# A change to a kernel

A Trainium2 kernel in raw Bass. Each change is traced through the code before it is run; then its result is given, and at the end why.

## The inputs

The reference program's inputs, by name, type and shape:

~~~text
x: float32 [2, 1024, 256]
ctx_1024: float32 [2, 77, 256]
mask_Bx1xSxS2_bk1: bool [2, 1, 1024, 77]
mask_Bx1xSxS2_ik1: int32 [2, 1, 1024, 77]
mask_BxSxS2_ik1: int32 [2, 1024, 77]
mask_BxS2_bf1: bool [2, 77]
L0_xattn_Wq: float32 [256, 256]
L0_xattn_bq: float32 [256]
L0_xattn_Wk: float32 [256, 256]
L0_xattn_bk: float32 [256]
L0_xattn_Wv: float32 [256, 256]
L0_xattn_bv: float32 [256]
L0_xattn_Wo: float32 [256, 256]
L0_xattn_bo: float32 [256]
L0_ffn_gate_w: float32 [8, 256]
L0_ffn_gate_b: float32 [8]
L0_ffn_expert_w: float32 [8, 256, 256]
L0_ffn_expert_b: float32 [8, 256]
L1_xattn_wq: float32 [256, 256]
L1_xattn_wk: float32 [256, 256]
L1_xattn_wv: float32 [256, 256]
L1_xattn_wo: float32 [256, 256]
L1_xattn_bo: float32 [256]
L1_ffn_rhs: float32 [256, 256]
L2_xattn_gamma: float32 [256]
L2_xattn_beta: float32 [256]
L2_ffn_gate_weight: float32 [8, 256]
L2_ffn_e_score_correction_bias: float32 [8]
L2_ffn_gate_proj: float32 [8, 128, 256]
L2_ffn_up_proj: float32 [8, 128, 256]
L2_ffn_down_proj: float32 [8, 256, 128]
L3_xattn_Wq: float32 [256, 1024]
L3_xattn_Wk: float32 [256, 256]
L3_xattn_Wv: float32 [256, 256]
L3_xattn_Wo: float32 [1024, 256]
L3_xattn_rel_pos_bias: float32 [16, 768]
L3_ffn_router_w: float32 [256, 8]
L3_ffn_router_b: float32 [8]
L3_ffn_w1: float32 [8, 256, 1024]
L3_ffn_b1: float32 [8, 1024]
L3_ffn_w2: float32 [8, 1024, 256]
L3_ffn_b2: float32 [8, 256]
L3_ffn_ow1: float32 [256, 1024]
L3_ffn_ob1: float32 [1024]
L3_ffn_ow2: float32 [1024, 256]
L3_ffn_ob2: float32 [256]
~~~

## The kernel

This version passes the check below. Parts that the changes do not touch are left out, as marked.

~~~python
import numpy as np
import concourse.bass as bass
from concourse import mybir
from contextlib import ExitStack
F32 = mybir.dt.float32
F32R = mybir.dt.float32r
BF16 = mybir.dt.bfloat16
I32 = mybir.dt.int32
U8 = mybir.dt.uint8
ALU = mybir.AluOpType
ACT = mybir.ActivationFunctionType
AX = mybir.AxisListType
P = 128
NT = 16
TB = 8
D = 256
CL = 77
HC = 8 * CL
QC = 4 * CL
NEG = -float(2 ** 50)
MAGIC = 12582912.0
NJ = 23
CAP = 320
OVER = 2048 - CAP
NS3 = 8 * CAP + OVER
NE3 = 8
# ... lines 27 to 40 left out
class Token:
    __slots__ = ("sem", "v", "t")
    def __init__(self):
        self.sem, self.v, self.t = None, None, None
class Past:
    def __init__(self, tok):
        self.tok = tok
    @property
    def v(self):
        return self.tok.v
    t = 0.0
class Steps:
# ... lines 53 to 58 stand in the diff
class Clock:
    W = 4096 / 1.2
# ... lines 61 to 66 left out
    def run(self, t, cost, act):
        while cost > 0:
            self.at(t)
            left = max((self.k + 1) * self.W - t, 0.01)
            rate = 1.0 if self.fast else 2.0
            part = min(left, cost * rate)
            self.busy += part * act / cost
            act -= act * (part / rate) / cost
            cost -= part / rate
            t += part
            if cost < 1e-6:
                break
        return t
class Lane:
    def __init__(self, sem, box):
        self.sem, self.n, self.prog, self.seen, self.box = sem, 0, [], {}, box
        self.t, self.clock = 0.0, None
    def wait(self, *toks):
        for k in toks:
            if k is None:
                continue
            if isinstance(k, list):
# ... lines 89 to 97 stand in the diff
    def own(self):
        self.n += 1
        return self.sem, self.n, 1
# ... lines 101 to 130 stand in the diff
    def get(self):
        while not self.q:
            yield
        return self.q.pop(0)
    def free(self, i, *toks):
        self.q.append((i, list(toks)))
    def after(self, *toks):
# ... lines 138 to 146 stand in the diff
            return ctx.enter_context(nc.sbuf_tensor("s_" + name, shape, dt))
        def under(name, cols, skip=0, dt=F32R):
# ... lines 149 to 151 left out
        def sem(name):
            return ctx.enter_context(nc.semaphore("q_" + name))
        box = Steps()
        PE, AC, DV, PO, SP = (Lane(sem(n), box) for n in ("pe", "act", "dve", "pool", "sp"))
        PE.clock = Clock()
        ps = ctx.enter_context(nc.psum_tensor("ps", [P, 8, 512], F32))
        X = sb("X", [P, NT, D])
        XN = sb("XN", [P, NT, D])
        XNT = sb("XNT", [P, 2, 2, 512])
        KS0 = under("KS0", 2464)
        KQ = sb("KQ", [P, 2464])
        PB = sb("PB", [P, 3, 640])
# ... lines 164 to 193 left out
        VAUG = sb("VAUG", [P, 2, 16, 17])
        LG = sb("LG", [P, 2, 8, 8])
        RT = sb("RT", [P, 2, 12, 64])
        RV = sb("RV", [P, 2, 24, 8])
        SLOT = sb("SLOT", [P, 2, 2, 8], I32)
        EIDF = sb("EIDF", [P, 2, 24])
# ... lines 200 to 206 stand in the diff
        IDX = sb("IDX", [P, 8, 16], I32)
        ST = sb("ST", [P, 4, 24])
# ... lines 209 to 220 left out
        OB = sb("OB", [P, P], BF16)
        MB = sb("MB", [P, 2, 84], BF16)
        RSQ = sb("RSQ", [P, 2, 256], BF16)
# ... lines 224 to 237 left out
        T = {}
        counts = {}
        dsem = {}
        def arrives(key):
            if key not in dsem:
                dsem[key] = sem("d_" + key)
            def counter():
                counts[key] = counts.get(key, 0) + 16
                return dsem[key], counts[key], 16
            return counter
        def dma(lane, key, o, i, cost=480.0):
            n = 4
            for st, c in o.ap:
                n *= c
            return lane.put(cost, lambda e: e.dma_start(o, i), arrives(key), lambda t: box.moved(t, n))
# ... lines 253 to 257 left out
        def need(*key):
            key = key if len(key) > 1 else key[0]
            while key not in T:
                yield
            return T[key]
        def needs(keys):
            out_ = []
# ... lines 265 to 330 left out
        rXS, rXST, rYB, rHB, rHT = Ring(2), Ring(2), Ring(3), Ring(2), Ring(2)
        def bank(g, cols=512, parts=P, off=0):
# ... lines 333 to 339 stand in the diff
            PE.quiet(cost, f)
# ... lines 341 to 350 stand in the diff
            cost = 65 + n / 0.96 + (0 if isinstance(s1, float) else 62)
            return DV.do(cost, lambda e: e.tensor_scalar(o, a, s1, s2, op0=op0, op1=op1)) if op1 is not None else \
                DV.do(cost, lambda e: e.tensor_scalar(o, a, s1, None, op0=op0))
        def stt(o, a, s, b_, op0, op1, n):
            return DV.do(65 + n / 0.96 + (0 if isinstance(s, float) else 62), lambda e: e.scalar_tensor_tensor(o, a, s, b_, op0=op0, op1=op1))
        def red(o, a, op, n, negate=False):
            return DV.do(65 + n / 0.96, lambda e: e.tensor_reduce(o, a, axis=AX.X, op=op, negate=negate))
# ... lines 358 to 364 stand in the diff
            return PO.do(150 + 2.5 * n / 1.2, lambda e: e.tensor_tensor(o, a, b_, op=op))
        ZSRC = XST[:, :, :, :].rearrange("p a b c -> p (a b c)")
        ONF = HB[0:33, 0, 0, :]
        def consts():
            fills = [(ONF, 1.0), (VAUG[0:CL, :, :, 16:17], 1.0), (PB[:, :, HC:640], 0.0), (OB[:, :], 1.0), (ZROW, 0.0),
                     (CN[0:CL, :, D:D + 1], 1.0), (MB[:, :, :], 0.0), (MB3[:, :, :], 0.0), (BASE[:, 0, 0:8], 0.0), (BASE[:, 0, 8:9], float(8 * CAP)), (BR[:, :].bitcast(F32), 0.0)]
            for k, (o, v) in enumerate(fills):
                f = PO.do(1400 if k == 10 else 200, lambda e, o=o, v=v: e.memset(o, v))
                PO.wait(f)
# ... lines 374 to 391 left out
        def zeros():
            for b in range(2):
                old = []
                for t in range(8 * b, 8 * b + 8):
                    old += yield from need("p0", t)
                for r in (rGA, rXS, rXST, rYB, rHB, rHT):
                    r.after(old)
                PO.wait(old)
            z = PO.do(400, lambda e: e.memset(ZSRC[:, 0:D], 0.0))
            SP.wait(z)
            for k in range(2):
                T["zero", k] = dma(SP, f"z{k}", xs_d[k].rearrange("(p r) d -> p (r d)", p=P), bc(ZSRC[:, 0:1], [[0, NJ], [1, D]]))
            none = ZSRC[:, D:D + P].bitcast(I32)
            z = PO.do(300, lambda e: e.memset(none, NOROW))
            SP.wait(z)
            whole = NR3 // P * P
            dma(SP, "z2", tok3_d[0:whole, :].rearrange("(p r) d -> p (r d)", p=P), bc(none[:, 0:1], [[0, NR3 // P], [1, P]]))
            T["zero", 2] = dma(SP, "z2", tok3_d[whole:, :], none[0:NR3 - whole, :])
            rXST.after(T["zero", 0], T["zero", 1], T["zero", 2])
            yield
        def ln4(src, toks, dst, wfree):
# ... lines 413 to 446 left out
            AC.wait(wfree, k)
# ... lines 448 to 465 left out
        def xn_turn(b, c, k):
# ... lines 467 to 469 left out
            for i in range(2):
# ... lines 471 to 475 left out
                AC.wait(fr, p)
# ... lines 477 to 483 left out
        def kv01(l, b):
# ... lines 485 to 498 left out
            rest, held = PB[:, e, 0:QC], PB[:, e, QC:HC].bitcast(F32R)
            if l == 0:
# ... lines 501 to 503 left out
                AC.wait(a)
# ... lines 505 to 507 left out
            else:
                AC.wait(p, ef)
# ... lines 510 to 526 left out
            AC.wait(p, T.get(("va", b)), T["fill"])
# ... lines 528 to 546 left out
        def lnq01(l, b, c):
# ... lines 548 to 553 left out
            for h in range(2):
# ... lines 555 to 558 left out
                AC.wait(p, fr)
                for j in range(2):
                    own = slice(64 * j, 64 * j + 64)
                    o, i = QS[q][own, 2 * h + j, :], ps[own, 4 + g, :]
                    if l == 0:
                        AC.wait(T["vec"])
# ... lines 565 to 569 left out
                for j in range(2):
                    own, other = slice(64 * j, 64 * j + 64), slice(64 - 64 * j, 128 - 64 * j)
# ... lines 572 to 581 left out
        def softmax(sl, mask):
# ... lines 583 to 593 left out
            AC.wait(a)
# ... lines 595 to 597 left out
        def turn(e, tok):
            u, uf = yield from rPT.get()
            g, gf = yield from gen.get()
            PE.wait(gf, tok)
            for j in range(4):
                p = tr(bank(g, 128, off=128 * j), PB[:, e, 128 * j:128 * j + 128], mark=j == 3)
            AC.wait(uf, p)
# ... lines 605 to 611 left out
            AC.wait(uf, p)
# ... lines 613 to 617 left out
        def att01(l, t, h):
# ... lines 619 to 632 left out
            sl, sf = yield from sco.get()
# ... lines 634 to 642 left out
            e, tok = yield from softmax(sl, p)
# ... lines 644 to 664 left out
        def tail01(l, t):
# ... lines 666 to 674 left out
            AC.wait(p, uf)
# ... lines 676 to 692 left out
        def first_max(v, oh, tmp, m, n, idx, tok, g=8):
            DV.wait(tok)
# ... lines 695 to 714 left out
        def logits(b, c, layer, wi, bias):
            k = yield from xn_chunk(b, c, layer)
            s, done, pt = yield from xn_turn(b, c, k)
            g, gf = yield from gen.get()
            PE.wait(gf, done, T["cst2"])
            for i in range(4):
                for k in range(2):
                    p = mm(bank(g, 8, off=8 * i), XNT[:, s, k, 128 * i:128 * i + 128], GW[:, wi, k, :], k == 0, k == 1, 8, mark=i + k == 4)
            rXNT.free(s, p)
            xfree[b, c] = pt
            DV.wait(p, T.get(("lgfree", b)), T["cst2"])
            o = LG[:, b, 4 * c:4 * c + 4, :]
            src = bank(g, 32).rearrange("p (t e) -> p t e", e=8)
            if bias is None:
                a = vcopy(o, src, 32)
            else:
                a = tt(o, src, bc(GB[:, bias:bias + 1], [[0, 4], [1, 8]]), ALU.add, 32)
            gen.free(g, a)
            T["lg", layer, b, c] = a
            yield
        def all_logits(b, layer):
            return [(yield from need("lg", layer, b, 0)), (yield from need("lg", layer, b, 1))]
        def dispatch(b, layer, oh1, oh2, tok):
            DV.wait(tok, T.get(("mbfree", b)), T["fill2"])
# ... lines 739 to 761 left out
            first = RV[:, b, 9, :]
# ... lines 763 to 780 left out
            sl = vcopy(SLOT[:, b, :, :], sf, 16)
            t3 = XST_E(b)
            a = tt(t3, bc(end[0:1, :], [[0, NJ], [1, 8]]), cst(C_END, [[8, NJ], [1, 8]], 1), ALU.is_le, NJ * 8)
            DV.wait(a)
            yield
            a = red(EIDF[0:1, b, 0:NJ], t3, ALU.add, NJ * 8)
            DV.wait(a, T.get(("eidfree", b)))
# ... lines 788 to 794 stand in the diff
                    sc = scatter(f"sc{b}", xs_d[b], XN[:, 8 * b + t, :], SLOT[:, b, k, t:t + 1])
                yield
            T["xs", layer, b] = sc
# ... lines 798 to 806 left out
        def weights0():
            raw = R2[:, 0:4096]
            d = dma(SP, "ew", raw.rearrange("p (k n) -> p k n", k=2), I["ew"].rearrange("(k p) n -> p k n", p=P))
            T["eb"] = dma(SP, "eb", EB, I["eb"])
            yield
            for b in range(2):
                AC.wait((yield from need("bvuse", b)))
            AC.wait(d, (yield from need("br", 0)), (yield from need("mk", 0)), (yield from need("ub")), (yield from need("ones")))
            for k in range(2):
                for j in range(4):
                    part = slice(2048 * k + 512 * j, 2048 * k + 512 * j + 512)
                    a = act(EWH[k][j], raw[:, part], ACT.Copy, 512)
                    yield
                    DV.wait(a)
                    a = tt(EWL[:, part], raw[:, part], EWH[k][j].bitcast(F32), ALU.subtract, 512)
                    yield
            DV.wait(T["cst2"])
            h = vcopy(GWR[:, :, 0:8], GW[:, 0], 16)
            DV.wait(h)
            T["ew"] = [a, tt(GWR[:, :, 8:16], GW[:, 0], GWR[:, :, 0:8].bitcast(F32), ALU.subtract, 16)]
            yield
        def gates0(b, c):
# ... lines 829 to 833 left out
            for i in range(2):
# ... lines 835 to 839 left out
                AC.wait(fr, p)
# ... lines 841 to 853 left out
            for i in range(4):
                own = slice(128 * i, 128 * i + 128)
# ... lines 856 to 875 left out
            AC.wait(d)
# ... lines 877 to 894 left out
        def prod0(t):
# ... lines 896 to 903 left out
            AC.wait(p, uf)
# ... lines 905 to 915 left out
            own = slice(128 * i, 128 * i + 128)
# ... lines 917 to 938 left out
        def route2(b):
# ... lines 940 to 942 left out
            AC.wait(lg)
# ... lines 944 to 994 left out
        regs = {}
        def expert(layer, b, j):
# ... lines 997 to 1006 left out
            PE.wait(eid, [Past(k) for k in rf])
# ... lines 1008 to 1012 left out
            AC.wait(p, uf)
# ... lines 1014 to 1028 left out
            AC.wait(p, hf)
# ... lines 1030 to 1042 left out
            AC.wait(p, tf)
# ... lines 1044 to 1054 left out
            if j % 2:
                AC.wait(p, yf)
# ... lines 1057 to 1073 left out
        def combine(layer, b, t):
# ... lines 1075 to 1080 left out
            PO.wait(sf, ys)
# ... lines 1082 to 1097 left out
        def rhs_quant():
# ... lines 1099 to 1116 left out
            for k in range(2):
# ... lines 1118 to 1121 left out
                AC.wait(p)
# ... lines 1123 to 1134 left out
            AC.wait(p)
# ... lines 1136 to 1142 left out
        def quant(b, c):
# ... lines 1144 to 1167 left out
            for i in range(4):
# ... lines 1169 to 1174 left out
                AC.wait(p, uf)
# ... lines 1176 to 1195 left out
        def att2(b, c):
# ... lines 1197 to 1213 left out
            AC.wait(a, ef)
# ... lines 1215 to 1225 left out
            AC.wait(p, uf)
# ... lines 1227 to 1231 left out
            for i in range(4):
                g, gf = yield from gen.get()
                PE.wait(gf, a, T["fill2"], T["cst2"])
# ... lines 1235 to 1243 left out
            for i in range(4):
                PO.wait(T["xn", 4, b, c], T["cst2"])
# ... lines 1246 to 1262 left out
        def prep3():
# ... lines 1264 to 1286 left out
            for b in range(2):
# ... lines 1288 to 1313 left out
                AC.wait(p, z1)
# ... lines 1315 to 1340 left out
                for h in range(2):
                    for j in range(5):
# ... lines 1343 to 1347 left out
                        AC.wait(p, used)
# ... lines 1349 to 1359 left out
        def ln3(b, c):
            k = yield from xn_chunk(b, c, 6)
            s, done, pt = yield from xn_turn(b, c, k)
            xfree[b, c] = pt
            T["q3", b, c] = (s, done)
            T["q3use", b, c] = []
        def att3(t, h):
# ... lines 1367 to 1373 left out
            if h == 0:
                rb, rf = yield from rRB.get()
                SP.wait(rf, T["prep3"])
# ... lines 1377 to 1397 left out
            PO.wait(a)
# ... lines 1399 to 1405 left out
            AC.wait(p, wf)
# ... lines 1407 to 1409 left out
            sl, sf = yield from sco.get()
# ... lines 1411 to 1433 left out
            AC.wait(a, rf)
# ... lines 1435 to 1442 left out
            PO.wait(a)
# ... lines 1444 to 1448 left out
            PE.wait(gf, toks, T["vwo", b])
            for j in range(5):
# ... lines 1451 to 1456 stand in the diff
            DV.wait(p, T.get(("x65", t)))
            a = tt(X[:, t, :], X[:, t, :], bank(g, D), ALU.add, D)
# ... lines 1459 to 1464 left out
        def keep3(b, c):
            t0 = 8 * b + 4 * c
            rows = x7_d[P * t0:P * t0 + 512, :].rearrange("(t p) d -> p t d", p=P)
            k = yield from need("xn", 7, b, c)
            xs = []
            for t in range(t0, t0 + 4):
                xs.append((yield from need("x", 7, t)))
            SP.wait(xs)
            dma(SP, f"x7{b}", rows[:, :, D:2 * D], X[:, t0:t0 + 4, :])
            SP.wait(k)
            T["x7", b, c] = dma(SP, f"x7{b}", rows[:, :, 0:D], XN[:, t0:t0 + 4, :])
            yield
        def prefix(out_, mask, n, tok):
            PE.wait(tok, T["ub"], T["fill2"])
# ... lines 1479 to 1483 left out
        def route3(b, c):
            k = 2 * b + c
            lg = yield from need("lg", 7, b, c)
            own = slice(32 * c, 32 * c + 32)
# ... lines 1488 to 1527 left out
            if k == 1:
                full, first, more = (FULL[:, j, :] for j in range(3))
# ... lines 1530 to 1554 left out
                x = ts(full, full, 128.0, None, ALU.mult, None, 8)
                y = ts(more, first, 128.0, float(NS3), ALU.mult, ALU.add, 8)
                DV.wait(x, y)
                yield
# ... lines 1559 to 1567 stand in the diff
            oh = RT[:, b, 0, own].rearrange("p (t e) -> p t e", e=8)
            for j in range(3 if b == 0 else 2):
                x = tt(RT[:, b, 3 + j, own].rearrange("p (t e) -> p t e", e=8), oh, bc(FULL[:, j, 0:1], [[0, n], [1, 8]]), ALU.mult, 8 * n)
# ... lines 1571 to 1589 left out
            DV.wait(x, T.get(("slotfree", b)))
            yield
# ... lines 1592 to 1603 stand in the diff
            if c == 1:
                T["slots3", b] = sc
            T["xn7use", b, c] = a
        XS3 = [ATT[:, :, :].rearrange("p a d -> p (a d)"), OT[:, :, :, :].rearrange("p a k n -> p (a k n)")] + [KQ[:, 512 * k:512 * k + 512] for k in range(4)]
        CNF = CN[:, :, :].rearrange("p b d -> p (b d)")
        XT3 = [v.rearrange("p (k n) -> p k n", k=2) for v in [CNF[:, 256 * k:256 * k + 256] for k in range(2)] + [XNT[:, a, k, 256 * j:256 * j + 256] for a in range(2) for k in range(2) for j in range(2)]]
        HT3 = [r[:, o:o + 1024].rearrange("p (m n) -> p m n", m=8) for r, o in ((R2, 4096), (R2, 5120), (R3, 0), (R3, 1024), (R4, 0), (R4, 1024))]
        FW = [R2[:, 0:4096], FWB[:, :], R1[:, 0:4096], R1[:, 4096:8192], XN[:, :, :].rearrange("p t d -> p (t d)")]
        rXS3, rXT3, rHT3, wide, rB2, rIDX = Ring(2), Ring(2), Ring(2), Ring(4), Ring(2), Ring(8)
        def chunks_of(x, early):
            if early:
                return [(x, P * x, NS3 + P * x, P, True)]
            n = CAP if x < 8 else OVER
            return [(x, c, CAP * x + c, min(P, n - c), False) for c in range(0, n, P)]
        order3 = (0, 1, 8, 2, 3, 4, 5, 6, 7)
        slot3 = dict(zip(order3, (2, 3, 4, 0, 1, 2, 3, 0, 1)))
        over = chunks_of(8, False)
        late3 = chunks_of(0, False) + chunks_of(1, False)
# ... lines 1622 to 1624 left out
        def weights3(x, early):
# ... lines 1626 to 1655 left out
            if early:
# ... lines 1657 to 1660 left out
                b1 = B1E[:, x % 2, :]
                SP.wait(fr)
                dyn(f"fw{s}", b1, lambda: I["b1"][:, bass.ds(regs["x", x], 1), :].rearrange("p o m -> p (o m)"), P * 8)
            else:
                def of(name):
                    return I[name][x:x + 1] if x < 8 else I["o" + name].unsqueeze(0)
                b1 = B1[:, x, :]
            SP.wait(fr, qf, T["va", 0], T["va", 1])
# ... lines 1669 to 1680 left out
        def dyn(key, o, i, n):
            return SP.put(480.0, lambda e: e.dma_start(o, i()), arrives(key), lambda t: box.moved(t, 4 * n))
        def load_eide(e, x):
# ... lines 1684 to 1691 stand in the diff
                    DV.wait((yield from need("rsquse", b)))
                PE.wait(DV.do(200, lambda e: e.memset(Z3, 0.0)))
                rXS3.after(*(yield from needs([("w1use", t) for t in range(NT)])))
# ... lines 1695 to 1711 stand in the diff
                    for h in range(2):
                        use.append((yield from need("vwouse", t, h)))
                rXS3.q += [(i, use) for i in range(2, 6)]
                lg = yield from needs([("lg", 7, b, c) for b in range(2) for c in range(2)])
                rXT3.q += [(i, lg) for i in range(2, 10)]
                rHT3.q += [(i, use) for i in range(2, 6)]
# ... lines 1718 to 1737 stand in the diff
            SP.wait(jf, [T["slots3", b] for b in range(1 if early else 2)])
            d = dma(SP, f"ix{j}", IDX[0:n, j, :], tok3_d[r0:r0 + n, 0:16])
# ... lines 1740 to 1742 left out
            PO.wait(sf, d, [T["x7", b, h] for b in range(1 if early else 2) for h in range(2)])
# ... lines 1744 to 1755 stand in the diff
            v, vf = yield from rHT3.get()
            ht = []
            ring, first = (gen, 4) if early else (wide, 0)
            for q in range(2):
                g, gf = yield from ring.get()
# ... lines 1761 to 1775 stand in the diff
            rXT3.free(u, p)
            g, gf = yield from gen.get()
            PE.wait(gf, ht)
            fns = [lambda e, m=m, g=g: e.matmul(bank(g, D, n), HT3[v][:, m, 0:n], w2[:, m, :], start=m == 0, stop=False) for m in range(8)]
            fns.append(lambda e, g=g: e.matmul(bank(g, D, n), ONES[:, 0:n], br, start=False, stop=True))
            p = when(x, c, early, 8 * 427 + 107, bank(g, D, n), *fns)
            rHT3.free(v, p)
            each(("done3", x, early), len(chunks_of(x, early)), p)
# ... lines 1784 to 1803 stand in the diff
            T["cts"] = ts(CTS[:, :, :, :], CT[:, :, :, :], 1.0 / 16, None, ALU.mult, None, 308)
            for w, n in enumerate(("L1_wk", "L1_wv", "L1_wq", "L1_wo")):
                T["w1", w] = dma(SP, f"w1{w}", W1[:, w], I[n].rearrange("(k p) n -> p k n", p=P))
            d = dma(PO, "m1", MK[:, 1, :], I["m1T"], cost=1040)
            yield
            DV.wait(d)
            T["mk", 1] = ts(MK[:, 1, :], MK[:, 1, :], 0.0, NEG, ALU.is_equal, ALU.mult, 1024)
            yield
            yield from rhs_quant_after()
# ... lines 1813 to 1815 left out
        def loads2():
            use = []
            for b in range(2):
                for c in range(2):
                    use += yield from need("qdone", 0, b, c)
            PO.wait(use)
            d = dma(PO, "m2", MK[:, 0, :], I["m2T"], cost=1040)
            DV.wait(d)
            yield
            T["mk", 2] = ts(MK[:, 0, :], MK[:, 0, :], 0.0, NEG, ALU.is_equal, ALU.mult, 1024)
            yield
        def loads3():
            use = []
            for t in range(NT):
                use += yield from need("p0", t)
            SP.wait(use, (yield from need("rawfree")))
            dma(SP, "gu", GU, I["gu"].rearrange("(k p) e n -> p k e n", p=P))
            T["gu"] = dma(SP, "gu", DN, I["dn"].rearrange("e p n -> p e n"))
            yield
        def prep3_after():
            yield from need("rhs")
            SP.wait((yield from need("mk", 2)))
# ... lines 1838 to 1898 stand in the diff
        def begin(op):
            t = op[0].t
            for k in op[1]:
                if k.v is None:
                    return None
# ... lines 1904 to 1918 stand in the diff
            for a in list(active):
                if a[3]:
                    continue
                box.ops, box.held = [], a[4]
# ... lines 1923 to 1931 left out
            best = None
            for a in active:
                if not a[3]:
                    continue
# ... lines 1936 to 1942 stand in the diff
                ops = best[1][3]
                n = 1
                while n < len(ops) and ops[n][0] is ops[0][0] and not ops[n][1]:
# ... lines 1946 to 1956 stand in the diff
                SP.play(e)
            @block.gpsimd
            def _(e):
                PO.play(e)
            @block.scalar
            def _(e):
                AC.play(e)
            @block.vector
            def _(e):
                DV.play(e)
            @block.tensor
            def _(e):
# ... lines 1969 to 2040 left out
    I = {k: nc.dram_tensor(f"in_{k}_dram", v.shape, mybir.dt.from_np(v.dtype), kind="ExternalInput").ap() for k, v in L.items()}
# ... lines 2042 to 2045 left out
~~~

## The check

Each version is built for the chip and then run in the instruction-level simulator with its race detector on. The run must end, and the outputs must be finite and agree with the reference within bounds. A version can fail by a data race, a semaphore race, a deadlock, NaN or inf, wrong values, a read of memory that it has not written, or a refusal by the build. The simulator fills memory that was never written with NaN and refuses most reads of bytes that still belong to an earlier tile.

## Change 1, to the kernel above

~~~diff
--- before.py
+++ after.py
@@ -53,6 +53,7 @@
     def __init__(self):
         self.ops, self.held = [], {}
         self.bus = 0.0
+        self.regs = {}
     def moved(self, start, n):
         self.bus = max(self.bus, start + 1100.0) + n / 360
         return self.bus + 900.0
@@ -89,9 +90,9 @@
                 self.wait(*k)
                 continue
             self.box.held.setdefault(self, []).append(k)
-    def put(self, cost, fn, counter=None, late=0.0):
+    def put(self, cost, fn, counter=None, late=0.0, case=None):
         tok = Token() if counter is not None else None
-        self.box.ops.append((self, self.box.held.pop(self, []), cost, fn, counter, tok, late))
+        self.box.ops.append((self, self.box.held.pop(self, []), cost, fn, counter, tok, late, case))
         return tok
     def quiet(self, cost, fn):
         self.put(cost, fn)
@@ -101,30 +102,39 @@
     def do(self, cost, fn, late=120.0):
         return self.put(cost, fn, self.own, late)
     def commit(self, op):
-        _, waits, cost, fn, counter, tok, late = op
+        _, waits, cost, fn, counter, tok, late, case = op
         start = self.t
+        need = {}
         for k in waits:
             if isinstance(k, Past):
                 continue
             start = max(start, k.t)
             if self.seen.get(k.sem, 0) < k.v:
-                self.seen[k.sem] = k.v
-                self.prog.append((0, k.sem, k.v))
+                need[k.sem] = max(need.get(k.sem, 0), k.v)
+        if case is None:
+            self.seen.update(need)
         self.t = self.clock.run(start, *cost) if self.clock else start + cost
-        if counter is None:
-            self.prog.append((1, fn, None, 0))
-        else:
+        inc = 0
+        if counter is not None:
             tok.sem, tok.v, inc = counter()
             tok.t = late(self.t) if callable(late) else self.t + late
-            self.prog.append((1, fn, tok.sem, inc))
+        self.prog.append((list(need.items()), fn, tok and tok.sem, inc, case))
     def play(self, eng):
-        for kind, a, *b in self.prog:
-            if kind == 0:
-                eng.wait_ge(a, b[0])
-            else:
-                i = a(eng)
-                if b[0] is not None and i is not None:
-                    i.then_inc(b[0], b[1])
+        def run(waits, fn, sem, inc):
+            for w in waits:
+                eng.wait_ge(*w)
+            i = fn(eng)
+            if sem is not None and i is not None:
+                i.then_inc(sem, inc)
+        for waits, fn, sem, inc, case in self.prog:
+            if case is None:
+                run(waits, fn, sem, inc)
+                continue
+            a, b, other = case
+            with eng.If_lt(self.box.regs[a], self.box.regs[b]):
+                run(waits, fn, sem, inc)
+            with eng.Else():
+                run([], other, sem, inc)
 class Ring:
     def __init__(self, n):
         self.q = [(i, []) for i in range(n)]
@@ -138,9 +148,8 @@
         self.q = [(i, t + list(toks)) for i, t in self.q]
 def bc(ap, dims):
     return bass.AP(tensor=ap.tensor, offset=ap.offset, ap=[list(ap.ap[0])] + [list(d) for d in dims])
-TUNE = dict(w=((0, 6, 0), (9, 3, 5), (6, 4, 5), (0, 7, 0), (0, 4, 0)), prio=(1, 0, 2, 3, 4), pen=(100.0, 0.0, 0.0), spen=(0.0, 0.0, 0.0, 8000.0, 0.0), lead=(7, 6, 7),
-            like=(1.0, 0.7, 0.3, 0.2))
-def build_model(nc, I, out, last=8, tune=TUNE):
+TUNE = {'w': ((0, 6, 0), (12, 6, 10), (12, 6, 10), (0, 8, 0), (0, 3, 0)), 'prio': (1, 0, 2, 3, 4), 'lead': (4, 4, 4), 'like': (1.0, 0.7, 0.3, 0.2), 'pen': {('ffn3', 3): (4000.0,)}, 'gate': (16, 16, 16, 16, 16, 16, 16, 16)}
+def build_model(nc, I, out, tune=TUNE):
     ctx = ExitStack()
     with ctx:
         def sb(name, shape, dt=F32):
@@ -200,7 +209,7 @@
         EID = sb("EID", [P, 2, 24], I32)
         CNT3 = sb("CNT3", [1, 20], I32)
         BASE = sb("BASE", [P, 5, 9])
-        FULL = sb("FULL", [P, 3, 8])
+        FULL = sb("FULL", [P, 4, 8])
         EIDE = sb("EIDE", [1, NE3], I32)
         B1E = sb("B1E", [P, 2, 8])
         MB3 = sb("MB3", [P, 4, 45], BF16)
@@ -333,7 +342,7 @@
             return ps[0:parts, 4 + g, off:off + cols]
         def mm(o, l, r, start, stop, n, dt="f", mark=False, tp=None):
             array = {"f": 4, "r": 1, "b": 1}[dt] * n / 2.4
-            cost = max(array, {"f": 214.0, "r": 107.0, "b": 30.0}[dt]), array
+            cost = max(array * (1.15 if dt == "b" else 1.02), {"f": 214.0, "r": 107.0, "b": 115.0}[dt]), array
             f = lambda e: e.matmul(o, l, r, start=start, stop=stop)
             if mark:
                 return PE.do(cost, f, late=230.0)
@@ -341,10 +350,10 @@
         def tr(o, i, parts=P, mark=False):
             f = lambda e: e.transpose(o, i, IDN[0:parts, 0:parts])
             if mark:
-                return PE.do((107.0, 107.0), f, late=230.0)
-            PE.quiet((107.0, 107.0), f)
+                return PE.do((115.0, 107.0), f, late=230.0)
+            PE.quiet((115.0, 107.0), f)
         def act(o, i, fn, n, **kw):
-            return AC.do(50 + n / 1.2 + 45 * len(kw), lambda e: e.activation(o, i, fn, **kw))
+            return AC.do(50 + n / 1.2 + 45 * len(kw) + 140 * ("scale" in kw and not isinstance(kw["scale"], float)), lambda e: e.activation(o, i, fn, **kw))
         def tt(o, a, b_, op, n):
             return DV.do(65 + n / 0.96, lambda e: e.tensor_tensor(o, a, b_, op=op))
         def ts(o, a, s1, s2, op0, op1, n):
@@ -358,7 +367,7 @@
         def vcopy(o, a, n):
             return DV.do(65 + n / 0.96, lambda e: e.tensor_copy(o, a))
         def recip(o, a, n):
-            return DV.do(65 + 6.4 * n, lambda e: e.reciprocal(o, a))
+            return DV.do(90 + 6.4 * n, lambda e: e.reciprocal(o, a))
         def pts(o, a, s1, s2, op0, op1, n):
             return PO.do(200 + n / 1.2, lambda e: e.tensor_scalar(o, a, s1, s2, op0=op0, op1=op1))
         def ptt(o, a, b_, op, n):
@@ -788,7 +797,7 @@
             yield
             T["eid", layer, b] = ts(EID[0:1, b, 0:NJ], EIDF[0:1, b, 0:NJ], 7.0, None, ALU.min, None, NJ)
             yield
-            PO.wait(sl, T["zero", b], T.get(("xsfree", b)), T["xn", layer, b, 0], T["xn", layer, b, 1])
+            PO.wait(sl, (yield from need("zero", b)), T.get(("xsfree", b)), T["xn", layer, b, 0], T["xn", layer, b, 1])
             sc = []
             for t in range(8):
                 for k in range(2):
@@ -1451,6 +1460,7 @@
                 p = mm(bank(g, D), PT[:, u, 128 * j:128 * j + 128], VWO[:, b, h, j, :], j == 0, j == 4, D, mark=j == 4)
             rPT.free(u, p)
             T["vwouse", t, h] = p
+            T["at3", 2 * t + h] = True
             yield
             if h == 1:
                 yield from need("x65", t)
@@ -1559,9 +1569,10 @@
                 x = tt(first, cst(C_E320, [[1, 8]]), full, ALU.subtract, 8)
                 DV.wait(x)
                 yield
-                x = tt(more, more, first, ALU.subtract, 8)
+                T["full"] = x = tt(more, more, first, ALU.subtract, 8)
                 DV.wait(x)
                 yield
+            DV.wait((yield from need("full")))
             n = 8 if b == 0 else 4
             own, t0 = (slice(0, 64), 0) if b == 0 else (own, 4 * c)
             rn = lambda j: RV[:, b, j, t0:t0 + n]
@@ -1592,12 +1603,12 @@
             x = tt(SLOT[:, b, 0, t0:t0 + n], rn(4), rn(7 if b == 0 else 6), ALU.add, n)
             if k == 3:
                 DV.wait(e)
-                v = ts(FULL[:, 1, :], BASE[:, 4, 0:8], float(CAP), None, ALU.min, None, 8)
+                v = ts(FULL[:, 3, :], BASE[:, 4, 0:8], float(CAP), None, ALU.min, None, 8)
                 DV.wait(v)
-                tt(CNT3[0:1, 8:16], FULL[0:1, 1, :], FULL[0:1, 0, :], ALU.subtract, 8)
+                tt(CNT3[0:1, 8:16], FULL[0:1, 3, :], FULL[0:1, 0, :], ALU.subtract, 8)
                 T["cnt3", 1] = ts(CNT3[0:1, 16:17], BASE[0:1, 4, 8:9], -float(8 * CAP), None, ALU.add, None, 1)
             yield
-            PO.wait(x, T["zero", 2], T["cst2"])
+            PO.wait(x, (yield from need("zero", 2)), T["cst2"])
             for t in range(t0, t0 + n):
                 sc = scatter(f"sc{b}", tok3_d, CST[:, C_TOK + 8 * b + t:C_TOK + 8 * b + t + P].bitcast(I32), SLOT[:, b, 0, t:t + 1])
                 yield
@@ -1684,8 +1695,9 @@
             r = e.alloc_register(f"x{x}")
             e.reg_load(r, EIDE[0:1, x:x + 1])
             regs["x", x] = e.snap(r, min_val=0, max_val=7)
-        creg = {}
-        Z3 = RSQ[:, :, :].rearrange("p k n -> p (k n)")
+        creg = box.regs
+        cells = {}
+        Z3 = RSQ[:, 0, 0:2]
         def counts3(k):
             if k == 0:
                 for b in range(2):
@@ -1695,17 +1707,20 @@
                 rXT3.after(*(yield from needs([("x", 5, t) for t in range(NT)])))
                 rHT3.after(*(yield from needs([("guuse", b) for b in range(2)])))
             n = yield from need("cnt3", k)
-            PE.wait(n)
-            def load(e):
+            def load(lane, e):
                 for x in range(9 if k else 1):
-                    creg["n", x, k == 0] = e.alloc_register(f"n{k}{x}")
-                    e.reg_load(creg["n", x, k == 0], CNT3[0:1, 8 * k + x:8 * k + x + 1])
+                    creg[lane, "n", x, k == 0] = e.alloc_register(f"n{k}{x}")
+                    e.reg_load(creg[lane, "n", x, k == 0], CNT3[0:1, 8 * k + x:8 * k + x + 1])
                 if k == 0:
                     for c in range(0, OVER, P):
-                        creg["c", c] = e.alloc_register(f"c{c}")
-                        e.reg_mov(creg["c", c], c)
-            T["creg", k] = PE.put((4000.0, 0.0), load, lambda: (None, 0, 0))
-            yield
+                        creg[lane, "c", c] = e.alloc_register(f"c{c}")
+                        e.reg_mov(creg[lane, "c", c], c)
+            for lane in (PE, AC, DV):
+                lane.wait(n, T["va", 0], T["va", 1])
+                cost = 4000.0 if k else 2000.0
+                T["creg", k, lane] = Past(lane.put((cost, 0.0) if lane is PE else cost, lambda e, lane=lane: load(lane, e), lambda: (None, 0, 0)))
+                yield
+            T["creg", k] = True
             if k == 1:
                 use = []
                 for t in range(NT):
@@ -1718,20 +1733,36 @@
                 wide.after(use)
                 T["late3"] = True
                 yield
+        def likely(x, c, early):
+            return 1.0 - x / NE3 if early else tune["like"][3 if x == 8 else c // P]
+        def case_of(lane, x, c, early):
+            return (lane, "c", c), (lane, "n", 0 if early else x, early)
         def when(x, c, early, cost, o, *fns):
             def both(e):
-                with e.If_lt(creg["c", c], creg["n", 0 if early else x, early]):
+                a, b = case_of(PE, x, c, early)
+                with e.If_lt(creg[a], creg[b]):
                     for f in fns:
                         i = f(e)
                     i.then_inc(PE.sem, 1)
                 with e.Else():
-                    e.matmul(o, OB[:, 0:o.shape[0]], Z3[:, 0:o.shape[-1]], start=True, stop=True).then_inc(PE.sem, 1)
-            likely = 1.0 - x / NE3 if early else tune["like"][3 if x == 8 else c // P]
-            return PE.put((300.0 + cost * likely, cost * likely), both, PE.own, 230.0)
+                    e.matmul(o[:, 0:2], OB[:, 0:o.shape[0]], Z3, start=True, stop=True).then_inc(PE.sem, 1)
+            cost *= likely(x, c, early)
+            return PE.put((300.0 + cost, cost), both, PE.own, 230.0)
+        def some_of(lane, x, c, early, cost, *fns):
+            def all_(e):
+                for f in fns:
+                    i = f(e)
+                return i
+            idle = VAUG[0:1, 1 if lane is DV else 0, :, :].rearrange("p h d -> p (h d)")
+            cells[lane] = cells.get(lane, 0) + 1
+            o = idle[:, cells[lane]:cells[lane] + 1]
+            other = (lambda e: e.activation(o, idle[:, 0:1], ACT.Copy)) if lane is AC else (lambda e: e.tensor_copy(o, idle[:, 0:1]))
+            lane.wait(T["creg", 0 if early else 1, lane])
+            return lane.put(300.0 + cost * likely(x, c, early), all_, lane.own, 120.0, (*case_of(lane, x, c, early), other))
         def ffn3(x, c, r0, n, early):
             for b in range(1 if early else 2):
                 yield from need("slots3", b)
-            k = yield from need("creg", 0 if early else 1)
+            yield from need("creg", 0 if early else 1)
             if not early:
                 yield from need("late3")
             j, jf = yield from rIDX.get()
@@ -1744,12 +1775,14 @@
             rows = x7_d[0:TB * P if early else NT * P, :]
             d = gather(f"x3{s}", rows, XS3[s][0:n, :], idx, bounds_check=rows.shape[0] - 1, oob_is_err=False)
             yield
+            if early:
+                yield from need("at3", tune["gate"][x])
             u, uf = yield from rXT3.get()
             g, gf = yield from gen.get()
-            PE.wait(gf, d, Past(k))
+            PE.wait(gf, d, T["creg", 0 if early else 1, PE])
             p = when(x, c, early, 214, bank(g, 256), *[lambda e, h=h, g=g: e.transpose(bank(g, n, off=128 * h), XS3[s][0:n, 128 * h:128 * h + 128], IDN[0:n, 0:n]) for h in range(2)])
             AC.wait(p, uf)
-            xt = act(XT3[u][:, :, 0:n], bank(g, 256).rearrange("p (h n) -> p h n", h=2)[:, :, 0:n], ACT.Copy, 2 * n)
+            xt = some_of(AC, x, c, early, 50 + 2 * n / 1.2, lambda e, g=g: e.activation(XT3[u][:, :, 0:n], bank(g, 256).rearrange("p (h n) -> p h n", h=2)[:, :, 0:n], ACT.Copy))
             gen.free(g, xt)
             yield
             w1, w2, b1, br, fw = yield from need("fw", x, early)
@@ -1761,15 +1794,13 @@
                 o = ps[:, first + g, :]
                 PE.wait(gf, xt, fw)
                 p = when(x, c, early, 8 * max(4 * n / 2.4, 214), o, *[lambda e, m=m, k=k, o=o, q=q: e.matmul(o[:, 128 * m:128 * m + n], w1[:, k, 128 * (4 * q + m):128 * (4 * q + m) + 128], XT3[u][:, k, 0:n], start=k == 0, stop=k == 1) for m in range(4) for k in range(2)])
-                for m in range(4):
-                    i, bias = o[:, 128 * m:128 * m + n], b1[:, 4 * q + m:4 * q + m + 1]
-                    h = HT3[v][:, 4 * q + m, 0:n]
-                    if q == 0:
-                        AC.wait(p, vf)
-                        a = act(h, i, ACT.Relu, 180, bias=bias)
-                    else:
-                        DV.wait(p, vf)
-                        a = ts(h, i, bias, 0.0, ALU.add, ALU.max, n)
+                io = [(HT3[v][:, 4 * q + m, 0:n], o[:, 128 * m:128 * m + n], b1[:, 4 * q + m:4 * q + m + 1]) for m in range(4)]
+                if q == 0:
+                    AC.wait(p, vf)
+                    a = some_of(AC, x, c, early, 980, *[lambda e, k=k: e.activation(k[0], k[1], ACT.Relu, bias=k[2]) for k in io])
+                else:
+                    DV.wait(p, vf)
+                    a = some_of(DV, x, c, early, 1040, *[lambda e, k=k: e.tensor_scalar(k[0], k[1], k[2], 0.0, op0=ALU.add, op1=ALU.max) for k in io])
                 ring.free(g, a)
                 ht.append(a)
                 yield
@@ -1784,20 +1815,15 @@
             yield
             y = XS3[s][0:n, D:2 * D]
             DV.wait(p, d)
-            a = tt(y, y, bank(g, D, n), ALU.add, D)
+            a = some_of(DV, x, c, early, 332, lambda e, g=g: e.tensor_tensor(y, y, bank(g, D, n), op=ALU.add))
             gen.free(g, a)
             yield
-            PO.wait(a)
+            PO.wait(a, d)
             d = scatter(f"o3{s}", out_rows, y, idx, bounds_check=NT * P - 1, oob_is_err=False)
             rXS3.free(s, d)
             rIDX.free(j, d)
             yield
         out_rows = out.rearrange("t p d -> (t p) d")
-        def store(t):
-            a = yield from need("x", last, t)
-            SP.wait(a)
-            T["out", t] = dma(SP, "out", out[t], X[:, t, :])
-            yield
         def loads():
             yield from need("kx", 0, 1)
             DV.wait(T["cst"])
@@ -1838,61 +1864,44 @@
             yield from prep3()
         def stream(b):
             out_ = []
-            def attention(l, f, n, c):
+            def add(cls, name, task):
+                out_.append((cls, name, task))
+            def attention(name, l, c):
                 for t in range(8 * b + 4 * c, 8 * b + 4 * c + 4):
-                    out_.extend((2, f(*l, t, h)) for h in range(2))
-                    if n is not None:
-                        out_.append((2, n(*l, t)))
-            def experts(layer):
-                out_.extend((0, expert(layer, b, j)) for j in range(NJ))
-                out_.extend((0, combine(layer, b, t)) for t in range(8))
-            out_ += [(1, kv01(0, b))]
+                    for h in range(2):
+                        add(2, name, att01(l, t, h) if l < 2 else att3(t, h))
+                    if l < 2:
+                        add(2, f"tail{l}", tail01(l, t))
+            add(1, "kv0", kv01(0, b))
             for c in range(2):
-                out_.append((1, lnq01(0, b, c)))
-                attention((0,), att01, tail01, c)
-                if last >= 2:
-                    out_.append((1, gates0(b, c)))
-                    out_.extend((0, prod0(t)) for t in range(8 * b + 4 * c, 8 * b + 4 * c + 4))
-            if last >= 3:
-                out_.append((1, kv01(1, b)))
-                for c in range(2):
-                    out_.append((1, lnq01(1, b, c)))
-                    attention((1,), att01, tail01, c)
-                    if last >= 4:
-                        out_.append((1, quant(b, c)))
-                    if last >= 5:
-                        out_.append((1, att2(b, c)))
-                    if last >= 6:
-                        out_.append((1, logits(b, c, 5, 1, None)))
-            if last >= 6:
-                out_.append((0, route2(b)))
-                experts(5)
-            if last >= 7:
-                for c in range(2):
-                    out_.append((1, ln3(b, c)))
-                    attention((), att3, None, c)
-                    if last >= 8:
-                        out_.append((1, logits(b, c, 7, 2, 16)))
-                        out_.append((0, route3(b, c)))
-                        out_.append((2, keep3(b, c)))
+                add(1, "lnq0", lnq01(0, b, c))
+                attention("att0", 0, c)
+                add(1, "gates0", gates0(b, c))
+                for t in range(8 * b + 4 * c, 8 * b + 4 * c + 4):
+                    add(0, "prod0", prod0(t))
+            add(1, "kv1", kv01(1, b))
+            for c in range(2):
+                add(1, "lnq1", lnq01(1, b, c))
+                attention("att1", 1, c)
+                add(1, "quant", quant(b, c))
+                add(1, "att2", att2(b, c))
+                add(1, "logits2", logits(b, c, 5, 1, None))
+            add(0, "route2", route2(b))
+            for j in range(NJ):
+                add(0, "expert", expert(5, b, j))
+            for t in range(8):
+                add(0, "combine", combine(5, b, t))
+            for c in range(2):
+                add(1, "ln3", ln3(b, c))
+                attention("att3", 3, c)
+                add(1, "logits3", logits(b, c, 7, 2, 16))
+                add(0, "route3", route3(b, c))
+                add(2, "keep3", keep3(b, c))
             return out_
-        def joint():
-            out_ = [consts(), weights0(), loads(), zeros()]
-            if last >= 5:
-                out_.append(loads2())
-            if last >= 6:
-                out_.append(loads3())
-            if last >= 7:
-                out_.append(prep3_after())
-            if last >= 8:
-                out_ += [weights3(x, True) for x in range(NE3)] + [weights3(x, False) for x in order3]
-            return out_
-        def early():
-            return [counts3(0)] + [ffn3(*c) for x in range(NE3) for c in chunks_of(x, True)] if last >= 8 else []
-        def ends():
-            if last >= 8:
-                return [counts3(1)] + [ffn3(*c) for c in late3]
-            return [store(t) for t in range(NT)]
+        joint = [(1, "consts", consts()), (1, "weights0", weights0()), (1, "loads", loads()), (1, "zeros", zeros()), (1, "loads2", loads2()), (1, "loads3", loads3()), (1, "prep3", prep3_after())]
+        joint += [(1, "weights3", weights3(x, True)) for x in range(NE3)] + [(1, "weights3", weights3(x, False)) for x in order3]
+        late = [(1, "counts3", counts3(1))] + [(1, "ffn3", ffn3(*c)) for c in late3]
+        early = [(1, "counts3", counts3(0))] + [(1, "ffn3", ffn3(*c)) for x in range(NE3) for c in chunks_of(x, True)]
         def take(ops):
             for op in ops:
                 op[0].commit(op)
@@ -1904,15 +1913,15 @@
                 t = max(t, k.t)
             return t
         take(box.ops)
-        streams = [(k, cls, [x for c, x in s if c == cls]) for k, s in enumerate((
-            [(1, x) for x in joint()], stream(0), stream(1), [(1, x) for x in ends()], [(1, x) for x in early()])) for cls in range(3)]
+        streams = [(k, cls, [(name, x) for c, name, x in s if c == cls]) for k, s in enumerate((joint, stream(0), stream(1), late, early)) for cls in range(3)]
         active = []
         pend = [s[2] for s in streams]
         seq = 0
         while any(pend) or active:
             for i, (k, cls, left) in enumerate(streams):
                 while left and sum(a[1] == i for a in active) < tune["w"][k][cls]:
-                    active.append([(cls, tune["prio"][k], seq), i, left.pop(0), [], {}])
+                    name, task = left.pop(0)
+                    active.append([(cls, tune["prio"][k], seq), i, task, [], {}, list(tune["pen"].get((name, k), (0.0,)))])
                     seq += 1
             active.sort(key=lambda a: a[0])
             moved = False
@@ -1936,7 +1945,7 @@
                 t = begin(a[3][0])
                 if t is None:
                     continue
-                t += tune["pen"][a[0][0]] + tune["spen"][a[1] // 3]
+                t += a[5][0]
                 if best is None or t < best[0]:
                     best = (t, a)
             if best is not None:
@@ -1946,11 +1955,13 @@
                     n += 1
                 take(ops[:n])
                 del ops[:n]
+                if len(best[1][5]) > 1 and not ops:
+                    del best[1][5][0]
             elif not moved:
                 raise RuntimeError("no task can go on: " + str(active))
         for k, v in counts.items():
             if k == "out" or k[0:2] in ("ys", "sc", "z0", "z1", "z2", "x7", "o3"):
-                SP.prog.append((0, dsem[k], v))
+                SP.prog.append(([(dsem[k], v)], lambda e: None, None, 0, None))
         with nc.Block() as block:
             @block.sync
             def _(e):
~~~

### Trace

1. Hunks in order.
- `Steps.regs` is a new dict. `put` and `commit` carry a `case`. `play` emits `If_lt`/`Else`, with the waits inside the `If` branch.
- `TUNE`, the cost constants and the `pen` lookup alter schedule order only. `FULL` grows to four rows.
- `zero` is taken by `need`. `full` and `at3` are new keys.
- `Z3` shrinks to `RSQ[:, 0, 0:2]`. `counts3` loads registers on PE, AC and DV.
- `some_of` guards the AC and DV steps of `ffn3`, and its other branch writes cells of `VAUG`.
- `PO.wait(a, d)` replaces `PO.wait(a)`. `store` and `last` are gone. The streams carry names.

2. `commit`: do ordinary ops keep their waits? `need[k.sem] = max(need.get(k.sem, 0), k.v)` collects them, and `if case is None: self.seen.update(need)` records them. A guarded op emits its waits in the `If` branch and leaves `seen` alone. An op after a skipped branch therefore does not believe that a skipped wait happened. A wait of 40 in a skipped guarded op is emitted again for the next AC op that needs 40. That closes this one.

3. Semaphore counts: does each path increment once? `run(waits, fn, sem, inc)` and `run([], other, sem, inc)` each attach one `then_inc` to the last instruction. For four Relu activations only the fourth increments. The Trainium skill's TensorE page says that ScalarE and VectorE queues are strict FIFO, so the fourth's increment stands for all four. `tok.v` is fixed by `own()` in either case.

4. Do the three engines take the same branch? `load` reads the same `CNT3` cells on each lane after `lane.wait(n, ...)`. The k=0 part reads cell 0. The k=1 part reads cells 8 to 16, and `T["cnt3", 1]` is the DV op after the one that writes 8 to 15. `c` comes from `reg_mov(..., c)`. The keys `(lane, "c", c)` and `(lane, "n", x, early)` match `case_of`, with x up to 8 and c up to 1664. `range(0, OVER, P)` with OVER = 1728 covers c = 0..1664. The conditions agree across lanes.

5. Are the registers filled before use in the builder? Each engine plays its own program in order. `some_of` waits on `T["creg", ..., lane]`, a `Past`. `begin` refuses the op while `k.v is None`, and `load`'s counter gives v = 0 at commit. `ffn3` first does `need("creg", ...)`, which is set True after all three lanes. So `load` precedes each use on its lane.

6. A skipped chunk, followed by hand: over-expert, c = 1664, count 200. PE waits for `gf`, `d`, then writes two columns of bank g. AC does not wait for `p`, bumps its semaphore and frees the bank with `xt`. Can the next owner collide? The first writer of a `gen` bank here is PE, which executes in order after the dummy matmul, and its later reader waits for that PE token. The skipped AC reads no PSUM. PE's own waits stay unconditional because `when` passes no case. The banks stay ordered.

7. Are ring waits lost when a first owner skips? The next `XT3` or `HT3` owner receives only `p` from PE. The initial lists for `HT3` are `guuse` and `vwouse`; `vwouse` is visibly a PE token (`T["vwouse", t, h] = p`). For `XNT` slots the list is `lg`, a DV token that follows PE reads. PE completes matmuls in program order, so `p` implies the older PE reads, and those PE reads waited for the writers. For `CN` slots the list is `("x", 5, t)`; the reads of CN lie in lines left out. The first owners there are early chunks, where x = 0 is taken for any positive count. Nothing printed breaks it.

8. `XS3` slot and scatter: with DV skipped, `a` no longer implies the gather. `PO.wait(a, d)` supplies it, where `d` is still the gather. The slot is freed by the scatter. In the taken case `a` follows `p`, hence the transposes too. A skipped chunk's rows hold `NOROW` indices under `bounds_check`, so they move nothing.

9. `idle`: `VAUG[0:1, 1 or 0, :, :]` flattens to 272 cells. Chunks number 8 early + 24 + 14 = 46, with two guarded AC and two guarded DV ops each, so the last cell index is 92. Each op writes its own cell and reads cell 0, which is never overwritten because counting begins at 1. AC and DV use different halves. Who writes cell 0? `kv01` does, with `T["va", b]` as the token of VAUG's use, and each lane's `load` waits for `T["va", 0], T["va", 1]`. `counts3(0)` first needs `w1use` of all 16 tiles, so the layer-1 attention has been traced by then.

10. Does anything else use VAUG's row 0 later? `weights3` has `SP.wait(fr, qf, T["va", 0], T["va", 1])`, which raises the question whether some destination there shares memory with VAUG. The destination lines are left out, so whether it includes row 0, cells 0 to 92, cannot be settled from the print. This stays the open risk.

11. Dummy matmul: `OB[:, 0:o.shape[0]]` is [128, n] bf16, `Z3` is [128, 2] bf16 and the output is [n, 2]. K = 128 agrees on both. `PE.wait(DV.do(200, ... memset(Z3, 0.0)))` orders the zeros, after `rsquse`. Skipped readers never read the unwritten columns, so no unwritten PSUM is met.

12. `FULL[:, 3, :]`: the old write to row 1 would change rows that other route steps multiply by. The new row is written by `v`, waited for, then read. `T["full"]` is set in the k == 1 trip and both later trips wait for it. The early exit of k == 0 stands in lines left out, but k == 1 can be active beside it.

13. `need("at3", tune["gate"][x])` with 16: set by `att3(8, 0)`, since 2*8+0 = 16. That belongs to stream 1, which takes nothing printed from the early chunks. An early task waiting there holds an `XS3` and an `IDX` slot, but no PSUM bank. `zero` by `need` only removes a possible missing key.

14. Final waits: `([(dsem[k], v)], lambda e: None, None, 0, None)` has the five fields that `play` unpacks, and the None result suppresses `then_inc`. The scatter keys `o3` are included, so the output has landed at the end.

15. Weighing: the guarded steps keep one increment per path, unconditional PE waits and the added gather wait. The riskiest access is the idle write into `VAUG`, closed as far as printed by `lane.wait(n, T["va", 0], T["va", 1])` and by separate cells. A clash with a `weights3` destination would give a race first. The forecast is a pass, with that reservation.

Verdict before the run: it passes the check (chance of passing: 62 in 100).

### Result

The version passed the check.

## Why change 1 passed

A near version failed with a data race:

~~~text
RaceCondition: Single-core race (core 0)
READ(s_KQ) without proper synchronization with prior op WRITE(s_KQ) that updates q_d_x32 to 32, but this READ only waited on q_d_x32 >= 16. Both are SDMA packets (numbered per (queue, engine) ring, over the whole run, in the order their producers registered them): prior is packets on SWDGE queue 0 (qPoolDynamic) engines 0,1,2,3,4,5,6,7,8,9,10,11,12,13,14,15 (#95 on engine 0); current is packets on SWDGE queue 0 (qPoolDynamic) engines 0,1,2,3,4,5,6,7,8,9,10,11,12,13,14,15 (#97 on engine 0): same ring (engine 0), but no packet from #95 up to (not including) #97 carries DMB, and a bit on the late [cut]
[cut]
~~~

From that version to this one (the hunks that bear on the fault; 13 others are left out):

~~~diff
--- before.py
+++ after.py
@@ -1816,5 +1819,5 @@
             gen.free(g, a)
             yield
-            PO.wait(a)
+            PO.wait(a, d)
             d = scatter(f"o3{s}", out_rows, y, idx, bounds_check=NT * P - 1, oob_is_err=False)
             rXS3.free(s, d)
~~~

The weak place is the final scatter of `ffn3`. In the kernel before the change the add into `y` was unconditional. Its `DV.wait(p, d)` always ran, so `PO.wait(a)` carried the order gather, add, scatter.

With `some_of`, the waits stand inside the `If_lt` branch: `run(waits, fn, sem, inc)` against `run([], other, sem, inc)`. A skipped add still increments the vector engine's semaphore, but it has waited for nothing. PE still waits for `d`, yet nothing in the skipped path joins PE to Pool. `PO.wait(a, d)` gives the scatter a direct wait on the gather, which it did not need before.

The near version has `PO.wait(a)`. Its message names `s_KQ`, the memory of `XS3` slots 2 to 5, and `q_d_x32`, the semaphore of key `f"x3{s}"` with s = 2. The write raises it to 32 while the read waited only for 16. The pair is likely the slot's second gather and the scatter that follows it.

The deciding rule is in the message, and the DMA page states it too: a DMA that reads what an earlier DMA wrote is not ordered after it by their shared ring, so the earlier one's completion must be waited for. The 13 other hunks between the two versions are not printed, so what they change cannot be read here; the printed one adds exactly the wait that the message misses.

On a chip. No chip run of this version is shown, and a pass in the simulator leaves that open.

The trace in hindsight. The forecast was right. Step 8 decided it: "with DV skipped, `a` no longer implies the gather. `PO.wait(a, d)` supplies it", which is the near version's fault. Step 15 nevertheless ranked the `VAUG` cells above that scatter.

Step 10 rested on the left-out destinations of `weights3`; the pass settles that doubt for this schedule and input only. Step 7 leaned on left-out readers of `CN` and argued only for x = 0; slot 1's first owner can be x = 1, whose guard may be false, so that part was unproven. Step 8's remark that skipped rows "move nothing" rests on left-out constants, and the near message shows the read is counted regardless.

To carry over. When an instruction and its waits move under a runtime branch whose other arm still increments, list every later waiter that reached a DMA only through that instruction, and check that each now waits on the DMA itself or on another instruction that waited for it on every path.
